# A change to a kernel

A Trainium2 kernel in raw Bass for eight cores. Each change is traced through the code before it is run; then its result is given, and at the end why.

## The inputs

The reference program's inputs, by name, type and shape, before any split over the cores:

~~~text
dense_ctx: float32 [2048, 16]
ids: int32 [2048, 32]
tbl_0: float32 [12500, 256]
tbl_1: float32 [1000, 256]
tbl_2: float32 [1250, 256]
tbl_3: float32 [12500, 256]
tbl_4: float32 [1250, 256]
tbl_5: float32 [1250, 256]
tbl_6: float32 [1000, 256]
tbl_7: float32 [12500, 256]
tbl_8: float32 [12500, 256]
tbl_9: float32 [1250, 256]
tbl_10: float32 [1250, 256]
tbl_11: float32 [1250, 256]
tbl_12: float32 [1250, 256]
tbl_13: float32 [1250, 256]
tbl_14: float32 [1250, 256]
tbl_15: float32 [1250, 256]
tbl_16: float32 [1250, 256]
tbl_17: float32 [12500, 256]
tbl_18: float32 [1000, 256]
tbl_19: float32 [1250, 256]
tbl_20: float32 [12500, 256]
tbl_21: float32 [12500, 256]
tbl_22: float32 [1250, 256]
tbl_23: float32 [1000, 256]
tbl_24: float32 [1000, 256]
tbl_25: float32 [1000, 256]
tbl_26: float32 [1250, 256]
tbl_27: float32 [1250, 256]
tbl_28: float32 [1000, 256]
tbl_29: float32 [1250, 256]
tbl_30: float32 [1250, 256]
tbl_31: float32 [1000, 256]
W_top1: float32 [512, 512]
b_top1: float32 [512]
W_top2: float32 [512, 256]
b_top2: float32 [256]
W_top3: float32 [256, 1]
~~~

## The kernel

This version passes the check below.

~~~python
from contextlib import ExitStack
import concourse.bass as bass
from concourse import mybir
P = 128
F32 = mybir.dt.float32
F32R = mybir.dt.float32r
I32 = mybir.dt.int32
U32 = mybir.dt.uint32
ALU = mybir.AluOpType
ACT = mybir.ActivationFunctionType
CORES = 8
N_FEAT = 32
DEPTH = 256
HALVES = DEPTH // P
N_DENSE = 16
TILES = 2
ROWS = TILES * P
LOOKED = (1, 6, 18, 23, 24, 25)
N_LOOK = len(LOOKED)
GATHERED = tuple(f for f in range(N_FEAT) if f not in LOOKED)
F = len(GATHERED)
SLOTS = GATHERED + LOOKED
ROW_TILES = 8
CHUNKS = 2 * N_LOOK
CHUNK_TILES = ROW_TILES // 2
GATHERS = ROWS * F // P
UNITS = GATHERS // 2
UNIT = 2 * P
LAST_UNIT = UNITS - 1
SPLIT_FROM = 2
SPLIT_CHUNK = 2 * SPLIT_FROM
PART_RING = 3
assert UNITS * UNIT == ROWS * F
X_RING = 28
PACE = 320
ONEHOT_RING = 4
STAGES_KEPT = 4
QUAD = P // N_FEAT
Q = P // QUAD
QUADS = TILES * Q
GROUP = 4
GROUPS = QUADS // GROUP
TILE_GROUPS = Q // GROUP
K_TILES = 4
B = 8
BLOCKS = ((8, 0), (16, 0), (24, 0), (24, 16))
SQUARES = (8, 24)
EARLY_BLOCKS, LATE_BLOCKS = (1, 2), (0, 3)
T_COLUMNS = (slice(16, 24), slice(24, 32), slice(0, 16))
T_PIECES = len(T_COLUMNS)
WARM_FIRST, WARM_IDS, WARM_LAST = 28, 8, 8
TABLE_AT = (0, 1, 3, 5, 7, 9)
LOOK_AT = {TABLE_AT[n]: (2 * n, 2 * n + 1) for n in range(N_LOOK)}
DOTS_FROM = TABLE_AT[-1]
SPLIT_AT = {TABLE_AT[n - 2]: (2 * n, 2 * n + 1) for n in range(SPLIT_FROM, N_LOOK)}
QUADS_A_STEP = 5
def quads_until(step):
    if step < DOTS_FROM:
        return 0
    whole = UNIT * min(step, UNITS) // F // QUAD
    return whole if step >= UNITS else min(whole, QUADS_A_STEP * (step - DOTS_FROM + 1))
def groups_until(step):
    return quads_until(step) // GROUP
FIRST_DONE = next(step for step in range(UNITS) if quads_until(step) >= Q)
STAGES = (None, None, "turn", "layer1a", "layer1b", "layer2", "layer3")
FIRST_TILE_AT = {FIRST_DONE + k: what for k, what in enumerate(STAGES)}
LAYER1_PARTS = {"layer1a": (0, 1), "layer1b": (2, 3)}
def by_dve(u):
    if u <= DOTS_FROM:
        return u % 2 == 0
    if FIRST_DONE < u <= FIRST_DONE + 2:
        return False
    return u % 2 == 0 and u != LAST_UNIT
def copied_by_dve(u):
    return sum(by_dve(v) or v == LAST_UNIT for v in range(u))
def copied_by_act(u):
    return sum(not by_dve(v) for v in range(u))
HALF_QUADS = (UNIT * LAST_UNIT + P) // F // QUAD
def unit_spans(u, at=0, end=UNIT):
    spans = []
    while at < end:
        row, slot = divmod(UNIT * u + at, F)
        left = end - at
        if slot or left < F:
            piece = (at, row, 1, slot, min(F - slot, left))
        else:
            piece = (at, row, left // F, 0, F)
        spans.append(piece)
        at += piece[2] * piece[4]
    return spans
def row_places():
    return [(q // Q, Q * j + q % Q) for q in range(QUADS) for j in range(QUAD)]
def operand_rows():
    def row(a, b):
        i, m = sorted((SLOTS[a], SLOTS[b]))
        return i * (2 * N_FEAT - i - 1) // 2 + (m - i - 1)
    n_pairs = N_FEAT * (N_FEAT - 1) // 2
    rows = []
    for m0, i0 in BLOCKS:
        for m in range(m0, m0 + B):
            for i in range(i0, i0 + 2 * B):
                if m == i:
                    rows.append(n_pairs + B * SQUARES.index(m0) + m - m0)
                elif m0 <= i < m:
                    rows.append(row(i - B, m - B))
                else:
                    rows.append(row(i, m))
    assert sorted(rows) == list(range(n_pairs + N_DENSE))
    return rows
def build(nc, ids, ids_looked, joined, tables, dense, w1, b1, w2, b2, w3, y):
    H1, H2 = w1.shape[2], w2.shape[2]
    M1, M2 = H1 // P, H2 // P
    TABLE_P = tables[0].shape[0]
    TABLE_SPLIT = TABLE_P // 16 * 16
    with ExitStack() as ctx:
        def sb(name, shape, dt=F32):
            return ctx.enter_context(nc.sbuf_tensor(name, shape, dt))
        def ps(name, shape):
            return ctx.enter_context(nc.psum_tensor(name, shape, F32))
        def sem(name):
            return ctx.enter_context(nc.semaphore(name))
        ids_sb = sb("ids_sb", [P, 2, GATHERS], I32)
        rows_sb = sb("rows_sb", [P, GATHERS], U32)
        X = sb("X", [P, X_RING, DEPTH])
        pace = sb("pace", [P, PACE])
        XT = sb("XT", [P, HALVES, ROWS, N_FEAT])
        ids_row = XT[0:1, 0, 0:N_LOOK * ROWS // N_FEAT, :].bitcast(I32).rearrange("p b f -> p (b f)").rearrange("p (n r) -> p n r", n=N_LOOK)
        ids_f32 = sb("ids_f32", [1, N_LOOK, ROWS], F32R)
        ones = sb("ones", [1, P], F32R)
        ones_f32 = sb("ones_f32", [1, P])
        row_of = sb("row_of", [P, ROW_TILES])
        stage = [sb(f"stage{k}", [P, ROW_TILES, DEPTH]) for k in range(STAGES_KEPT)]
        def chunk_of(q):
            n, c = divmod(q, 2)
            return stage[n % STAGES_KEPT][0:TABLE_P, CHUNK_TILES * c:CHUNK_TILES * (c + 1), :]
        onehot = [sb(f"onehot{k}", [P, CHUNK_TILES, ROWS], F32R) for k in range(ONEHOT_RING)]
        part_hi = [sb(f"part_hi{k}", [P, CHUNK_TILES, DEPTH], F32R) for k in range(PART_RING)]
        part_lo = [sb(f"part_lo{k}", [P, CHUNK_TILES, DEPTH], F32R) for k in range(PART_RING)]
        Z = sb("Z", [P, N_FEAT, Q])
        T = sb("T", [P, 2, N_FEAT, N_FEAT // 2])
        TT = sb("TT", [P, K_TILES, P])
        h1 = sb("h1", [P, M1, P])
        h2 = sb("h2", [P, M2, P])
        y_sb = sb("y_sb", [1, TILES, P])
        dense_sb = sb("dense_sb", [P, TILES, N_DENSE])
        w1_sb = sb("w1_sb", [P, K_TILES, H1])
        w2_sb = sb("w2_sb", [P, M1, H2])
        w3_sb = sb("w3_sb", [P, M2])
        b1_sb = sb("b1_sb", [P, M1])
        b2_sb = sb("b2_sb", [P, M2])
        ident = sb("ident", [P, P])
        below = sb("below", [P, B, B])
        xt_ps = [ps(f"xt_ps{k}", [P, HALVES, UNIT]) for k in range(2)]
        dots_ps = [ps(f"dots_ps{k}", [P, GROUP, P]) for k in range(2)]
        def turned_rows(u, h):
            return xt_ps[u % 2][:, h, :]
        def last_rows(e, h):
            if e == 0:
                return xt_ps[LAST_UNIT % 2][:, h, 0:P]
            return (xt_ps[1 - LAST_UNIT % 2][:, 0, 0:P], banks[0][:, 0, :])[h]
        banks = [ps(f"bank{k}", [P, 4, P]) for k in range(4)]
        look_ps = [[banks[h][:, 2 * k:2 * k + 2, :].rearrange("p a b -> p (a b)") for h in range(HALVES)] for k in range(2)]
        PAIR_TILES = CHUNK_TILES // 2
        x_ps = [banks[2 + b][:, :, :].rearrange("p (r a) d -> p r (a d)", r=PAIR_TILES) for b in range(2)]
        turn_banks = [banks[0:3], [xt_ps[0][:, :, :].rearrange("p h (k b) -> p (h k) b", b=P),
                                   dots_ps[0],
                                   xt_ps[1][:, :, :].rearrange("p h (k b) -> p (h k) b", b=P)]]
        TURNED_AT = {EARLY_BLOCKS[0]: (0, 0), EARLY_BLOCKS[1]: (1, 0), LATE_BLOCKS[0]: (2, 0), LATE_BLOCKS[1]: (2, 1)}
        H2_BANK = (0, 1)
        Y_BANK = 2
        WARM_BANK = 3
        ids_ps = [dots_ps[n // 2 % 2][:, 2 * (n % 2):2 * (n % 2) + 2, :].rearrange("p a b -> p (a b)") for n in range(N_LOOK)]
        ID_PAIRS = (N_LOOK + 1) // 2
        ids_landed = sem("ids_landed")
        ids_row_landed = sem("ids_row_landed")
        ids_f32_ready = sem("ids_f32_ready")
        ones_ready = sem("ones_ready")
        ids_spread = sem("ids_spread")
        table_landed = [sem(f"table_landed{n}") for n in range(N_LOOK)]
        dense_landed = sem("dense_landed")
        w1_landed = sem("w1_landed")
        w2_landed = sem("w2_landed")
        small_landed = sem("small_landed")
        gathered = [sem(f"gathered{g}") for g in range(GATHERS)]
        paced = sem("paced")
        rows_ready = sem("rows_ready")
        row_of_ready = sem("row_of_ready")
        onehot_ready = sem("onehot_ready")
        looked_up = sem("looked_up")
        hi_ready = sem("hi_ready")
        x_staged = sem("x_staged")
        lo_ready = sem("lo_ready")
        looked_stored = sem("looked_stored")
        ident_zeroed = sem("ident_zeroed")
        ident_ready = sem("ident_ready")
        below_ready = sem("below_ready")
        turned = sem("turned")
        xt_by_dve = sem("xt_by_dve")
        xt_by_act = sem("xt_by_act")
        dots_done = sem("dots_done")
        z_by_dve = sem("z_by_dve")
        z_by_act = sem("z_by_act")
        z_turned = sem("z_turned")
        squares_set = sem("squares_set")
        t_ready = sem("t_ready")
        c_turned = sem("c_turned")
        tt_by_dve = sem("tt_by_dve")
        tt_by_act = sem("tt_by_act")
        h1_summed = sem("h1_summed")
        h1_by_act = sem("h1_by_act")
        h1_by_dve = sem("h1_by_dve")
        h2_summed = sem("h2_summed")
        h2_by_act = sem("h2_by_act")
        h2_by_dve = sem("h2_by_dve")
        y_summed = sem("y_summed")
        y_ready = sem("y_ready")
        y_stored = sem("y_stored")
        block = ctx.enter_context(nc.Block())
        @block.sync
        def _(sp):
            def load_table(n):
                if n >= STAGES_KEPT:
                    assert n - STAGES_KEPT < SPLIT_FROM
                    sp.wait_ge(looked_up, 2 * HALVES * (n - STAGES_KEPT + 1))
                for rows in (slice(0, TABLE_SPLIT), slice(TABLE_SPLIT, TABLE_P)):
                    sp.dma_start(stage[n % STAGES_KEPT][rows, :, :], tables[n][rows, :, :]).then_inc(table_landed[n], 16)
            sp.dma_start(ids_sb[:, :, :], ids).then_inc(ids_landed, 16)
            sp.dma_start(ids_row[:, :, :], ids_looked).then_inc(ids_row_landed, 16)
            for n in range(N_LOOK):
                load_table(n)
            sp.dma_start(dense_sb[:, :, :], dense).then_inc(dense_landed, 16)
            sp.dma_start(w1_sb[:, :, :], w1).then_inc(w1_landed, 16)
            sp.dma_start(w2_sb[:, :, :], w2).then_inc(w2_landed, 16)
            sp.dma_start(b1_sb[:, :], b1).then_inc(small_landed, 16)
            sp.dma_start(b2_sb[:, :], b2).then_inc(small_landed, 16)
            sp.dma_start(w3_sb[:, :], w3).then_inc(small_landed, 16)
            sp.wait_ge(y_ready, TILES)
            sp.dma_start(y, y_sb[:, :, :].rearrange("o t b -> o (t b)")).then_inc(y_stored, 16)
            sp.wait_ge(y_stored, 16)
        @block.gpsimd
        def _(pool):
            pool.iota(row_of[:, :], pattern=[[1, ROW_TILES]], base=0, channel_multiplier=ROW_TILES,
                      allow_small_or_imprecise_dtypes=True).then_inc(row_of_ready, 1)
            pool.memset(ones_f32[:, :], 1.0).then_inc(ones_ready, 1)
            pool.memset(ident[:, :], 0.0).then_inc(ident_zeroed, 1)
            pool.wait_ge(ident_zeroed, 1)
            pool.affine_select(out=ident[:, :], in_=ident[:, :], compare_op=ALU.not_equal, fill=1.0,
                               base=0, pattern=[[-1, P]], channel_multiplier=1).then_inc(ident_ready, 1)
            pool.memset(below[:, :, :], 1.0).then_inc(below_ready, 1)
            pool.wait_ge(below_ready, 1)
            pool.affine_select(out=below[:, :, :], in_=below[:, :, :], compare_op=ALU.is_gt, fill=0.0, base=0,
                               pattern=[[1, B], [-1, B]], channel_multiplier=0).then_inc(below_ready, 1)
            pool.wait_ge(rows_ready, 1)
            for g in range(GATHERS):
                if g > 0:
                    if g >= X_RING and g % 2 == 0:
                        pool.wait_ge(turned, (g - X_RING) // 2 + 1)
                    pool.memset(pace[:, :], 0.0).then_inc(paced, 1)
                    pool.wait_ge(paced, g)
                pool.indirect_dma_start(
                    X[:, g % X_RING, :], None, joined, bass.IndirectOffsetOnAxis(rows_sb[:, g:g + 1], 0)
                ).then_inc(gathered[g], 16)
        @block.tensor
        def _(pe):
            def wait_copied(u):
                if copied_by_dve(u):
                    pe.wait_ge(xt_by_dve, copied_by_dve(u))
                if copied_by_act(u):
                    pe.wait_ge(xt_by_act, copied_by_act(u))
            def turn_unit(u):
                if u >= 2:
                    wait_copied(u - 1)
                for e in range(2):
                    g = 2 * u + e
                    pe.wait_ge(gathered[g], 16)
                    for h in range(HALVES):
                        last = pe.transpose(turned_rows(u, h)[:, e * P:(e + 1) * P], X[:, g % X_RING, h * P:(h + 1) * P],
                                            ident[:, :])
                last.then_inc(turned, 1)
            def turn_half(e):
                if e == 0:
                    wait_copied(LAST_UNIT - 1)
                else:
                    wait_copied(LAST_UNIT)
                    pe.wait_ge(y_ready, 1)
                g = 2 * LAST_UNIT + e
                pe.wait_ge(gathered[g], 16)
                for h in range(HALVES):
                    last = pe.transpose(last_rows(e, h), X[:, g % X_RING, h * P:(h + 1) * P], ident[:, :])
                last.then_inc(turned, 1)
            def keep_warm(turns):
                for _ in range(turns):
                    pe.transpose(banks[WARM_BANK][:, 0, :], ident[:, :], ident[:, :])
            def spread_ids(pair):
                if pair >= 2:
                    pe.wait_ge(onehot_ready, 4 * (pair - 1))
                tables_left = min(2, N_LOOK - 2 * pair)
                pe.matmul(dots_ps[pair % 2][:, 0:2 * tables_left, :].rearrange("p a b -> p (a b)"), ones[:, :],
                          ids_f32[:, 2 * pair:2 * pair + tables_left, :].rearrange("p n b -> p (n b)"),
                          start=True, stop=True).then_inc(ids_spread, 1)
            def look_up(q):
                n, c = divmod(q, 2)
                if c == 0:
                    pe.wait_ge(table_landed[n], 32)
                pe.wait_ge(onehot_ready, q + 1)
                if n < SPLIT_FROM:
                    for h in range(HALVES):
                        if c == 0 and n > 0:
                            pe.wait_ge(looked_stored, HALVES * (n - 1) + h + 1)
                        for r in range(CHUNK_TILES):
                            last = pe.matmul(look_ps[n % 2][h], chunk_of(q)[:, r, h * P:(h + 1) * P],
                                             onehot[q % ONEHOT_RING][0:TABLE_P, r, :].bitcast(F32),
                                             start=(c == 0 and r == 0), stop=(c == 1 and r == CHUNK_TILES - 1))
                        last.then_inc(looked_up, 1)
                    return
                at = q - SPLIT_CHUNK
                for part, ready, count in ((part_hi, hi_ready, at + 1), (part_lo, lo_ready, 2 * at + 2)):
                    pe.wait_ge(ready, count)
                    for h in range(HALVES):
                        if c == 0 and part is part_hi:
                            pe.wait_ge(looked_stored, HALVES * (n - 1) + h + 1)
                        for r in range(CHUNK_TILES):
                            last = pe.matmul(look_ps[n % 2][h], part[q % PART_RING][0:TABLE_P, r, h * P:(h + 1) * P],
                                             onehot[q % ONEHOT_RING][0:TABLE_P, r, :],
                                             start=(c == 0 and part is part_hi and r == 0),
                                             stop=(c == 1 and part is part_lo and r == CHUNK_TILES - 1))
                        if part is part_lo:
                            last.then_inc(looked_up, 1)
            def dots(first, end):
                for q in range(first, end):
                    g, place = divmod(q, GROUP)
                    if q == 0:
                        pe.wait_ge(looked_stored, HALVES * N_LOOK)
                    if g >= 2 and place == 0:
                        pe.wait_ge(z_by_dve, g - 1)
                        pe.wait_ge(z_by_act, g - 1)
                    for h in range(HALVES):
                        rows = XT[:, h, QUAD * q:QUAD * (q + 1), :].rearrange("p b f -> p (b f)")
                        last = pe.matmul(dots_ps[g % 2][:, place, :], rows, rows,
                                         start=(h == 0), stop=(h == HALVES - 1))
                    if place == GROUP - 1:
                        last.then_inc(dots_done, 1)
            def turn_c(t, blocks):
                if t > 0:
                    pe.wait_ge(y_ready, t)
                for k in blocks:
                    bank, place = TURNED_AT[k]
                    m0, i0 = BLOCKS[k]
                    if k in EARLY_BLOCKS:
                        pe.wait_ge(z_turned, T_PIECES * t + EARLY_BLOCKS.index(k) + 1)
                    else:
                        pe.wait_ge(t_ready, t + 1)
                    pe.transpose(turn_banks[t][bank][:, place, :], T[:, i0 // (2 * B), m0:m0 + B, :].rearrange("p m i -> p (m i)"),
                                 ident[:, :]).then_inc(c_turned, 1)
            def layer1(t, m, blocks):
                for k in blocks:
                    if k in EARLY_BLOCKS:
                        pe.wait_ge(tt_by_act, len(EARLY_BLOCKS) * t + EARLY_BLOCKS.index(k) + 1)
                    else:
                        pe.wait_ge(tt_by_dve, t + 1)
                    last = pe.matmul(banks[m][:, m, :], w1_sb[:, k, m * P:(m + 1) * P], TT[:, k, :],
                                     start=(k == EARLY_BLOCKS[0]), stop=(k == LATE_BLOCKS[-1]))
                if LATE_BLOCKS[-1] in blocks:
                    last.then_inc(h1_summed, 1)
            def layer2(t):
                for k in range(M1):
                    if k == 0:
                        pe.wait_ge(h1_by_dve, M1 // 2 * t + 1)
                    pe.wait_ge((h1_by_act, h1_by_dve)[k % 2], M1 // 2 * t + k // 2 + 1)
                    for m in range(M2):
                        last = pe.matmul(banks[H2_BANK[m]][:, m, :], w2_sb[:, k, m * P:(m + 1) * P], h1[:, k, :],
                                         start=(k == 0), stop=(k == M1 - 1))
                        if k == M1 - 1:
                            last.then_inc(h2_summed, 1)
            def layer3(t):
                for k in range(M2):
                    pe.wait_ge((h2_by_act, h2_by_dve)[k], t + 1)
                    last = pe.matmul(banks[Y_BANK][0:1, 3, :], w3_sb[:, k:k + 1], h2[:, k, :],
                                     start=(k == 0), stop=(k == M2 - 1))
                last.then_inc(y_summed, 1)
            pe.wait_ge(ident_ready, 1)
            keep_warm(WARM_FIRST)
            pe.wait_ge(ids_f32_ready, 2)
            for pair in range(2):
                spread_ids(pair)
            keep_warm(WARM_IDS)
            for step in range(UNITS):
                for q in LOOK_AT.get(step, ()):
                    look_up(q)
                    if q % 4 == 3 and q // 4 + 2 < ID_PAIRS:
                        spread_ids(q // 4 + 2)
                if step != LAST_UNIT:
                    turn_unit(step)
                else:
                    turn_half(0)
                if quads_until(step) > quads_until(step - 1):
                    wait_copied(step)
                    dots(quads_until(step - 1), quads_until(step))
                what = FIRST_TILE_AT.get(step)
                if what == "turn":
                    turn_c(0, EARLY_BLOCKS + LATE_BLOCKS)
                if what == "layer1a":
                    pe.wait_ge(w1_landed, 16)
                    pe.wait_ge(w2_landed, 16)
                    pe.wait_ge(small_landed, 48)
                for m in LAYER1_PARTS.get(what, ()):
                    layer1(0, m, EARLY_BLOCKS + LATE_BLOCKS)
                if what == "layer2":
                    layer2(0)
                if what == "layer3":
                    layer3(0)
            pe.wait_ge(xt_by_dve, copied_by_dve(LAST_UNIT) + 1)
            dots(quads_until(UNITS - 1), HALF_QUADS)
            turn_half(1)
            pe.wait_ge(xt_by_dve, copied_by_dve(LAST_UNIT) + 2)
            pe.wait_ge(xt_by_act, copied_by_act(UNITS))
            dots(HALF_QUADS, QUADS)
            keep_warm(WARM_LAST)
            turn_c(TILES - 1, EARLY_BLOCKS)
            for k in EARLY_BLOCKS:
                for m in range(M1):
                    layer1(TILES - 1, m, (k,))
                    if k == EARLY_BLOCKS[1] and m == 0:
                        turn_c(TILES - 1, LATE_BLOCKS)
            for m in range(M1):
                layer1(TILES - 1, m, LATE_BLOCKS)
            layer2(TILES - 1)
            layer3(TILES - 1)
        def copy_turned(engine_copy, u):
            for at, row, rows, slot, slots in unit_spans(u):
                done = engine_copy(XT[:, :, row:row + rows, slot:slot + slots],
                                   xt_ps[u % 2][:, :, at:at + rows * slots].rearrange("p h (b f) -> p h b f", f=slots))
            return done
        def copy_last_turned(engine_copy, e, h):
            for at, row, rows, slot, slots in unit_spans(LAST_UNIT, e * P, (e + 1) * P):
                done = engine_copy(XT[:, h, row:row + rows, slot:slot + slots],
                                   last_rows(e, h)[:, at - e * P:at - e * P + rows * slots].rearrange("p (b f) -> p b f", f=slots))
            return done
        def copy_dots(engine_copy, g, samples):
            first = GROUP * g % Q
            for j in samples:
                own = slice(N_FEAT * j, N_FEAT * (j + 1))
                done = engine_copy(Z[own, :, first:first + GROUP].rearrange("p m q -> p q m"), dots_ps[g % 2][own, :, own])
            return done
        @block.vector
        def _(dve):
            def make_onehot(q):
                n, c = divmod(q, 2)
                if c == 0:
                    dve.wait_ge(ids_spread, n // 2 + 1)
                if q >= ONEHOT_RING:
                    dve.wait_ge(looked_up, HALVES * (q - ONEHOT_RING + 1))
                rows = row_of[0:TABLE_P, CHUNK_TILES * c:CHUNK_TILES * (c + 1)].rearrange("p (r o) -> p r o", o=1)
                each = ids_ps[n][0:TABLE_P, :].rearrange("p (o b) -> p o b", o=1)
                shape = [TABLE_P, CHUNK_TILES, ROWS]
                dve.tensor_tensor(onehot[q % ONEHOT_RING][0:TABLE_P, :, :], each.broadcast_to(shape), rows.broadcast_to(shape),
                                  ALU.is_equal).then_inc(onehot_ready, 1)
            def make_lo(q):
                at = q - SPLIT_CHUNK
                if at >= PART_RING:
                    dve.wait_ge(looked_up, HALVES * (q - PART_RING + 1))
                dve.wait_ge(hi_ready, at + 1)
                for b in range(2):
                    tiles = slice(PAIR_TILES * b, PAIR_TILES * (b + 1))
                    dve.wait_ge(x_staged, 2 * at + b + 1)
                    dve.tensor_tensor(part_lo[q % PART_RING][0:TABLE_P, tiles, :], x_ps[b][0:TABLE_P],
                                      part_hi[q % PART_RING][0:TABLE_P, tiles, :].bitcast(F32),
                                      ALU.subtract).then_inc(lo_ready, 1)
            def group_dots(g):
                dve.wait_ge(dots_done, g + 1)
                copy_dots(dve.tensor_copy, g, range(0, QUAD // 2)).then_inc(z_by_dve, 1)
            def turn_z(t):
                dve.wait_ge(z_by_dve, TILE_GROUPS * (t + 1))
                dve.wait_ge(z_by_act, TILE_GROUPS * (t + 1))
                if t > 0:
                    dve.wait_ge(c_turned, K_TILES * t)
                for columns in T_COLUMNS:
                    dve.transpose(T[:, :, columns, :].rearrange("p c m i -> p m c i"), Z[:, columns, :]).then_inc(z_turned, 1)
                if t == 0:
                    dve.wait_ge(below_ready, 2)
                    dve.wait_ge(dense_landed, 16)
                dve.wait_ge(z_turned, T_PIECES * (t + 1))
                def square(m):
                    return T[:, m // (2 * B), m:m + B, m % (2 * B):m % (2 * B) + B]
                for m in SQUARES:
                    done = dve.copy_predicated(square(m), below[:, :, :].bitcast(U32), square(m - B))
                done.then_inc(squares_set, 1)
                dve.wait_ge(squares_set, t + 1)
                for s, m in enumerate(SQUARES):
                    half = T[:, m // (2 * B), :, :].rearrange("p m i -> p (m i)")
                    at = m * 2 * B + m % (2 * B)
                    diagonal = half[:, at:at + (B - 1) * (2 * B + 1) + 1:2 * B + 1]
                    done = dve.tensor_copy(diagonal, dense_sb[:, t, B * s:B * s + B])
                done.then_inc(t_ready, 1)
            def operand(t):
                dve.wait_ge(c_turned, K_TILES * (t + 1))
                dve.tensor_copy(TT[:, 0:K_TILES:3, :], turn_banks[t][2][:, 0:2, :]).then_inc(tt_by_dve, 1)
            def relu1(t, m):
                dve.wait_ge(h1_summed, M1 * t + m + 1)
                dve.tensor_scalar(h1[:, m, :], banks[m][:, m, :], b1_sb[:, m:m + 1], 0.0,
                                  ALU.add, ALU.max).then_inc(h1_by_dve, 1)
            def relu2(t):
                m = 1
                dve.wait_ge(h2_summed, M2 * t + m + 1)
                dve.tensor_scalar(h2[:, m, :], banks[H2_BANK[m]][:, m, :], b2_sb[:, m:m + 1], 0.0,
                                  ALU.add, ALU.max).then_inc(h2_by_dve, 1)
            dve.wait_ge(ids_landed, 16)
            dve.tensor_tensor(rows_sb[:, :], ids_sb[:, 0, :], ids_sb[:, 1, :], ALU.add).then_inc(rows_ready, 1)
            dve.wait_ge(row_of_ready, 1)
            for q in range(ONEHOT_RING):
                make_onehot(q)
            for step in range(UNITS):
                if by_dve(step):
                    dve.wait_ge(turned, step + 1)
                    copy_turned(dve.tensor_copy, step).then_inc(xt_by_dve, 1)
                if step == LAST_UNIT:
                    dve.wait_ge(turned, UNITS)
                    for h in range(HALVES):
                        done = copy_last_turned(dve.tensor_copy, 0, h)
                    done.then_inc(xt_by_dve, 1)
                for q in LOOK_AT.get(step, ()):
                    if q + ONEHOT_RING < CHUNKS:
                        make_onehot(q + ONEHOT_RING)
                for q in SPLIT_AT.get(step, ()):
                    make_lo(q)
                for g in range(groups_until(step - 1), groups_until(step)):
                    group_dots(g)
                    if g == TILE_GROUPS - 1:
                        turn_z(0)
                what = FIRST_TILE_AT.get(step)
                if what == "turn":
                    operand(0)
                if what == "layer1a":
                    dve.wait_ge(small_landed, 48)
                for m in LAYER1_PARTS.get(what, ()):
                    if m % 2 == 1:
                        relu1(0, m)
                if what == "layer2":
                    relu2(0)
            dve.wait_ge(turned, UNITS + 1)
            copy_last_turned(dve.tensor_copy, 1, 0).then_inc(xt_by_dve, 1)
            for g in range(groups_until(UNITS - 1), GROUPS):
                group_dots(g)
            turn_z(TILES - 1)
            operand(TILES - 1)
            for m in range(1, M1, 2):
                relu1(TILES - 1, m)
            relu2(TILES - 1)
        @block.scalar
        def _(act):
            def copy(dst, src):
                return act.activation(dst, src, ACT.Copy)
            def make_hi(q):
                at = q - SPLIT_CHUNK
                act.wait_ge(table_landed[q // 2], 32)
                if at >= PART_RING:
                    act.wait_ge(looked_up, HALVES * (q - PART_RING + 1))
                copy(part_hi[q % PART_RING][0:TABLE_P], chunk_of(q)).then_inc(hi_ready, 1)
                for b in range(2):
                    if at > 0:
                        act.wait_ge(lo_ready, 2 * (at - 1) + b + 1)
                    copy(x_ps[b][0:TABLE_P], chunk_of(q)[:, PAIR_TILES * b:PAIR_TILES * (b + 1), :]).then_inc(x_staged, 1)
            def store_looked(n):
                for h in range(HALVES):
                    act.wait_ge(looked_up, HALVES * (2 * n + 1) + h + 1)
                    copy(XT[:, h, :, F + n], look_ps[n % 2][h]).then_inc(looked_stored, 1)
            def group_dots(g):
                act.wait_ge(dots_done, g + 1)
                if g == TILE_GROUPS:
                    act.wait_ge(z_turned, T_PIECES)
                copy_dots(copy, g, range(QUAD // 2, QUAD)).then_inc(z_by_act, 1)
            def operand(t):
                for e, k in enumerate(EARLY_BLOCKS):
                    act.wait_ge(c_turned, K_TILES * t + e + 1)
                    copy(TT[:, k, :], turn_banks[t][e][:, 0, :]).then_inc(tt_by_act, 1)
            def relu1(t, m):
                act.wait_ge(h1_summed, M1 * t + m + 1)
                act.activation(h1[:, m, :], banks[m][:, m, :], ACT.Relu,
                               bias=b1_sb[:, m:m + 1]).then_inc(h1_by_act, 1)
            def relu2(t):
                m = 0
                act.wait_ge(h2_summed, M2 * t + m + 1)
                act.activation(h2[:, m, :], banks[H2_BANK[m]][:, m, :], ACT.Relu,
                               bias=b2_sb[:, m:m + 1]).then_inc(h2_by_act, 1)
            def out(t):
                act.wait_ge(y_summed, t + 1)
                copy(y_sb[:, t, :], banks[Y_BANK][0:1, 3, :]).then_inc(y_ready, 1)
            act.wait_ge(ones_ready, 1)
            copy(ones[:, :], ones_f32[:, :]).then_inc(ids_f32_ready, 1)
            act.wait_ge(ids_row_landed, 16)
            copy(ids_f32[:, :, :], ids_row[:, :, :]).then_inc(ids_f32_ready, 1)
            for step in range(UNITS):
                for q in LOOK_AT.get(step, ()):
                    if q % 2 == 1:
                        store_looked(q // 2)
                if step != LAST_UNIT and not by_dve(step):
                    act.wait_ge(turned, step + 1)
                    copy_turned(copy, step).then_inc(xt_by_act, 1)
                for q in SPLIT_AT.get(step, ()):
                    make_hi(q)
                for g in range(groups_until(step - 1), groups_until(step)):
                    group_dots(g)
                what = FIRST_TILE_AT.get(step)
                if what == "turn":
                    operand(0)
                if what == "layer1a":
                    act.wait_ge(small_landed, 48)
                for m in LAYER1_PARTS.get(what, ()):
                    if m % 2 == 0:
                        relu1(0, m)
                if what == "layer2":
                    relu2(0)
                if what == "layer3":
                    out(0)
            act.wait_ge(turned, UNITS + 1)
            copy_last_turned(copy, 1, 1).then_inc(xt_by_act, 1)
            for g in range(groups_until(UNITS - 1), GROUPS):
                group_dots(g)
            operand(TILES - 1)
            for m in range(0, M1, 2):
                relu1(TILES - 1, m)
            relu2(TILES - 1)
            out(TILES - 1)
def kernel(**inputs):
    import numpy as np
    import concourse.bacc as bacc
    from concourse.bass_utils import run_bass_kernel_spmd
    nc = bacc.Bacc("TRN2", target_bir_lowering=False, num_devices=1)
    per_core = [{} for _ in range(CORES)]
    def given(name, parts):
        parts = [np.ascontiguousarray(a) for a in parts]
        for arrays, a in zip(per_core, parts):
            arrays[name] = a
        return nc.dram_tensor(name, parts[0].shape, mybir.dt.from_np(parts[0].dtype), kind="ExternalInput").ap()
    def same(name, a):
        return given(name, [np.ascontiguousarray(a)] * CORES)
    joined = [np.asarray(inputs[f"tbl_{f}"]) for f in GATHERED]
    before = np.cumsum([0] + [t.shape[0] for t in joined[:-1]]).astype(np.int32)
    def pairs(a):
        return a.reshape(GATHERS, P).T
    ids_in = np.asarray(inputs["ids"])
    assert ids_in.shape[0] == CORES * ROWS
    ids = ids_in[:, list(GATHERED)].reshape(CORES, ROWS, F)
    before = pairs(np.broadcast_to(before, (ROWS, F)))
    ids = given("ids", [np.stack([pairs(ids[c]), before], axis=1) for c in range(CORES)])
    ids_looked = given("ids_looked", list(ids_in[:, list(LOOKED)].reshape(CORES, ROWS, N_LOOK).transpose(0, 2, 1)[:, None]))
    joined = same("joined", np.concatenate(joined, axis=0))
    tables = [np.asarray(inputs[f"tbl_{f}"]) for f in LOOKED]
    tables = [same(f"tbl_{f}", t.reshape(-1, ROW_TILES, DEPTH)) for f, t in zip(LOOKED, tables)]
    tile, lane = np.array(row_places()).T
    dense_in = np.asarray(inputs["dense_ctx"]).reshape(CORES, ROWS, N_DENSE)
    dense = np.empty((CORES, P, TILES, N_DENSE), dense_in.dtype)
    dense[:, lane, tile] = dense_in
    dense = given("dense_ctx", list(dense))
    def by_partition(w):
        return w.reshape(-1, P, w.shape[1]).transpose(1, 0, 2)
    w1 = same("w1", by_partition(np.asarray(inputs["W_top1"])[operand_rows()]))
    b1 = same("b1", np.asarray(inputs["b_top1"]).reshape(-1, P).T)
    w2 = same("w2", by_partition(np.asarray(inputs["W_top2"])))
    b2 = same("b2", np.asarray(inputs["b_top2"]).reshape(-1, P).T)
    w3 = same("w3", np.asarray(inputs["W_top3"]).reshape(-1, P).T)
    y = nc.dram_tensor("y", (1, ROWS), F32, kind="ExternalOutput").ap()
    build(nc, ids, ids_looked, joined, tables, dense, w1, b1, w2, b2, w3, y)
    result = run_bass_kernel_spmd(nc, per_core, core_ids=list(range(CORES)))
    y = np.stack([r["y"][0] for r in result.results])
    return y[:, tile * P + lane].reshape(-1, 1)
~~~

## The check

Each version is built for the chip and then run in the instruction-level simulator with its race detector on. The run must end, and the outputs must be finite and agree with the reference within bounds. A version can fail by a data race, a semaphore race, a deadlock, NaN or inf, wrong values, a read of memory that it has not written, or a refusal by the build. The simulator fills memory that was never written with NaN and refuses most reads of bytes that still belong to an earlier tile. The race detector takes semaphore waits and drains, with what follows from them, as order. Queue order serves between TensorE's matmuls and transposes, except in the row-tile case below; on another engine it does not order a compute instruction's write after an earlier compute instruction's read, whatever the distance. It also counts as data races, when nothing orders them, two engines on one PSUM bank and 32-partition quadrant, reads included; two matmuls from different row tiles of one tiling mode into one bank and quadrant; and two Pool instructions in which different Q7 cores both read or both write the same 16 partitions, the cores being counted from each operand's start partition. A wait on an engine's compute instruction covers its earlier compute instructions. Most reads of SBUF or PSUM bytes last written under another tensor's name are refused, padding included.

## Change 1, to the kernel above

~~~diff
--- before.py
+++ after.py
@@ -27,14 +27,14 @@
 UNITS = GATHERS // 2
 UNIT = 2 * P
 LAST_UNIT = UNITS - 1
-SPLIT_FROM = 2
+SPLIT_FROM = 1
 SPLIT_CHUNK = 2 * SPLIT_FROM
 PART_RING = 3
 assert UNITS * UNIT == ROWS * F
 X_RING = 28
 PACE = 320
 ONEHOT_RING = 4
-STAGES_KEPT = 4
+STAGE_RING = 8
 QUAD = P // N_FEAT
 Q = P // QUAD
 QUADS = TILES * Q
@@ -49,11 +49,15 @@
 T_COLUMNS = (slice(16, 24), slice(24, 32), slice(0, 16))
 T_PIECES = len(T_COLUMNS)
 WARM_FIRST, WARM_IDS, WARM_LAST = 28, 8, 8
-TABLE_AT = (0, 1, 3, 5, 7, 9)
-LOOK_AT = {TABLE_AT[n]: (2 * n, 2 * n + 1) for n in range(N_LOOK)}
-DOTS_FROM = TABLE_AT[-1]
-SPLIT_AT = {TABLE_AT[n - 2]: (2 * n, 2 * n + 1) for n in range(SPLIT_FROM, N_LOOK)}
+FIRST_CHUNKS = 3
+LOOK_AT = {0: tuple(range(FIRST_CHUNKS)), **{step: (FIRST_CHUNKS + step - 1,) for step in range(1, CHUNKS - FIRST_CHUNKS + 1)}}
+DOTS_FROM = CHUNKS - FIRST_CHUNKS
+ONEHOTS_AHEAD = 2
 QUADS_A_STEP = 5
+def copied_at(step):
+    if step < DOTS_FROM:
+        return (step - 1,) if step > 0 else ()
+    return (step - 1, step) if step == DOTS_FROM else (step,)
 def quads_until(step):
     if step < DOTS_FROM:
         return 0
@@ -129,10 +133,9 @@
         ones = sb("ones", [1, P], F32R)
         ones_f32 = sb("ones_f32", [1, P])
         row_of = sb("row_of", [P, ROW_TILES])
-        stage = [sb(f"stage{k}", [P, ROW_TILES, DEPTH]) for k in range(STAGES_KEPT)]
+        stage = [sb(f"stage{k}", [P, CHUNK_TILES, DEPTH]) for k in range(STAGE_RING)]
         def chunk_of(q):
-            n, c = divmod(q, 2)
-            return stage[n % STAGES_KEPT][0:TABLE_P, CHUNK_TILES * c:CHUNK_TILES * (c + 1), :]
+            return stage[q % STAGE_RING][0:TABLE_P, :, :]
         onehot = [sb(f"onehot{k}", [P, CHUNK_TILES, ROWS], F32R) for k in range(ONEHOT_RING)]
         part_hi = [sb(f"part_hi{k}", [P, CHUNK_TILES, DEPTH], F32R) for k in range(PART_RING)]
         part_lo = [sb(f"part_lo{k}", [P, CHUNK_TILES, DEPTH], F32R) for k in range(PART_RING)]
@@ -176,7 +179,7 @@
         ids_f32_ready = sem("ids_f32_ready")
         ones_ready = sem("ones_ready")
         ids_spread = sem("ids_spread")
-        table_landed = [sem(f"table_landed{n}") for n in range(N_LOOK)]
+        chunk_landed = [sem(f"chunk_landed{q}") for q in range(CHUNKS)]
         dense_landed = sem("dense_landed")
         w1_landed = sem("w1_landed")
         w2_landed = sem("w2_landed")
@@ -218,16 +221,21 @@
         block = ctx.enter_context(nc.Block())
         @block.sync
         def _(sp):
-            def load_table(n):
-                if n >= STAGES_KEPT:
-                    assert n - STAGES_KEPT < SPLIT_FROM
-                    sp.wait_ge(looked_up, 2 * HALVES * (n - STAGES_KEPT + 1))
+            def load_chunk(q):
+                n, c = divmod(q, 2)
+                if q >= STAGE_RING:
+                    freed = q - STAGE_RING
+                    if freed < SPLIT_CHUNK:
+                        sp.wait_ge(looked_up, HALVES * (freed + 1))
+                    else:
+                        sp.wait_ge(x_staged, 2 * (freed - SPLIT_CHUNK + 1))
                 for rows in (slice(0, TABLE_SPLIT), slice(TABLE_SPLIT, TABLE_P)):
-                    sp.dma_start(stage[n % STAGES_KEPT][rows, :, :], tables[n][rows, :, :]).then_inc(table_landed[n], 16)
+                    sp.dma_start(stage[q % STAGE_RING][rows, :, :],
+                                 tables[n][rows, CHUNK_TILES * c:CHUNK_TILES * (c + 1), :]).then_inc(chunk_landed[q], 16)
             sp.dma_start(ids_sb[:, :, :], ids).then_inc(ids_landed, 16)
             sp.dma_start(ids_row[:, :, :], ids_looked).then_inc(ids_row_landed, 16)
-            for n in range(N_LOOK):
-                load_table(n)
+            for q in range(CHUNKS):
+                load_chunk(q)
             sp.dma_start(dense_sb[:, :, :], dense).then_inc(dense_landed, 16)
             sp.dma_start(w1_sb[:, :, :], w1).then_inc(w1_landed, 16)
             sp.dma_start(w2_sb[:, :, :], w2).then_inc(w2_landed, 16)
@@ -300,8 +308,7 @@
                           start=True, stop=True).then_inc(ids_spread, 1)
             def look_up(q):
                 n, c = divmod(q, 2)
-                if c == 0:
-                    pe.wait_ge(table_landed[n], 32)
+                pe.wait_ge(chunk_landed[q], 32)
                 pe.wait_ge(onehot_ready, q + 1)
                 if n < SPLIT_FROM:
                     for h in range(HALVES):
@@ -510,19 +517,20 @@
             for q in range(ONEHOT_RING):
                 make_onehot(q)
             for step in range(UNITS):
-                if by_dve(step):
-                    dve.wait_ge(turned, step + 1)
-                    copy_turned(dve.tensor_copy, step).then_inc(xt_by_dve, 1)
+                for q in LOOK_AT.get(step, ()):
+                    if ONEHOT_RING <= q + ONEHOTS_AHEAD < CHUNKS:
+                        make_onehot(q + ONEHOTS_AHEAD)
+                    if q >= SPLIT_CHUNK:
+                        make_lo(q)
+                for u in copied_at(step):
+                    if by_dve(u):
+                        dve.wait_ge(turned, u + 1)
+                        copy_turned(dve.tensor_copy, u).then_inc(xt_by_dve, 1)
                 if step == LAST_UNIT:
                     dve.wait_ge(turned, UNITS)
                     for h in range(HALVES):
                         done = copy_last_turned(dve.tensor_copy, 0, h)
                     done.then_inc(xt_by_dve, 1)
-                for q in LOOK_AT.get(step, ()):
-                    if q + ONEHOT_RING < CHUNKS:
-                        make_onehot(q + ONEHOT_RING)
-                for q in SPLIT_AT.get(step, ()):
-                    make_lo(q)
                 for g in range(groups_until(step - 1), groups_until(step)):
                     group_dots(g)
                     if g == TILE_GROUPS - 1:
@@ -552,7 +560,7 @@
                 return act.activation(dst, src, ACT.Copy)
             def make_hi(q):
                 at = q - SPLIT_CHUNK
-                act.wait_ge(table_landed[q // 2], 32)
+                act.wait_ge(chunk_landed[q], 32)
                 if at >= PART_RING:
                     act.wait_ge(looked_up, HALVES * (q - PART_RING + 1))
                 copy(part_hi[q % PART_RING][0:TABLE_P], chunk_of(q)).then_inc(hi_ready, 1)
@@ -591,13 +599,16 @@
             copy(ids_f32[:, :, :], ids_row[:, :, :]).then_inc(ids_f32_ready, 1)
             for step in range(UNITS):
                 for q in LOOK_AT.get(step, ()):
-                    if q % 2 == 1:
-                        store_looked(q // 2)
-                if step != LAST_UNIT and not by_dve(step):
-                    act.wait_ge(turned, step + 1)
-                    copy_turned(copy, step).then_inc(xt_by_act, 1)
-                for q in SPLIT_AT.get(step, ()):
-                    make_hi(q)
+                    if q >= SPLIT_CHUNK:
+                        make_hi(q)
+                    if q > 0 and q % 2 == 0:
+                        store_looked(q // 2 - 1)
+                for u in copied_at(step):
+                    if u == DOTS_FROM:
+                        store_looked(N_LOOK - 1)
+                    if u != LAST_UNIT and not by_dve(u):
+                        act.wait_ge(turned, u + 1)
+                        copy_turned(copy, u).then_inc(xt_by_act, 1)
                 for g in range(groups_until(step - 1), groups_until(step)):
                     group_dots(g)
                 what = FIRST_TILE_AT.get(step)
~~~

### Trace

1. Hunks in order.
 - Constants: `SPLIT_FROM` 2→1, so `SPLIT_CHUNK` is 2; `STAGE_RING = 8` replaces `STAGES_KEPT`.
 - Schedule: `LOOK_AT` becomes {0:(0,1,2), 1:(3,), …, 9:(11,)}; `DOTS_FROM` = 12−3 = 9; `ONEHOTS_AHEAD = 2`; `copied_at`; `TABLE_AT` and `SPLIT_AT` go.
 - `stage`: eight half-size buffers indexed by chunk, with `chunk_of` to match.
 - `chunk_landed[12]` replaces `table_landed[6]`.
 - SP: `load_chunk`, with waits on `looked_up` or `x_staged`.
 - PE `look_up`: waits `chunk_landed[q]` per chunk.
 - DVE: one-hot and lo work come before the unit copies, which trail one step at steps below `DOTS_FROM`.
 - ACT `make_hi`: waits `chunk_landed[q]`.
 - ACT loop: `make_hi` comes before `store_looked`, then the trailing copies.

2. Space and shapes. Stage was 4 × 8 × 256 × 4 = 32,768 bytes a partition and is now 8 × 4 × 256 × 4 = 32,768. `chunk_of` is a `[TABLE_P, 4, 256]` view, and the DMA takes `tables[n][rows, 4c:4c+4, :]`, which has the same shape. Nothing grows except six semaphores. Closed.

3. Is the stage ring reused too early? Chunk 8 takes slot 0, with freed = 0 < 2, so SP waits `looked_up` ≥ 2, meaning both halves of `look_up(0)`. Chunk 9 waits for 4, which covers `look_up(1)`. Chunk 10 takes slot 2 and waits `x_staged` ≥ 2. Chunk 2 is read only by ACT, in the hi copy and then two x copies; the second x copy makes the count 2, and a wait on it covers the earlier copies. Chunk 11 waits for 4. PE never reads stage for split chunks, since it uses `part_hi` and `part_lo`. Closed by `sp.wait_ge(x_staged, 2 * (freed - SPLIT_CHUNK + 1))`.

4. Do the one-hots come in order and fit? Before the loop, 0 to 3 are made. At step 0, q=0 and q=1 give 2 and 3, which are below `ONEHOT_RING` and skipped; q=2 makes 4 after `looked_up` ≥ 2. Step 1 makes 5 after `looked_up` ≥ 4. Step 7 (q=9) makes 11 after `looked_up` ≥ 16, that is, after `look_up(7)`. q=10 and q=11 give 12 and 13, which are skipped. Each wait names the previous user of its slot. One-hot 8 (n=4) waits `ids_spread` ≥ 3; pair 2 is spread after `look_up(3)` at step 1, while one-hot 8 is made at step 4. Closed.

5. Part ring and lo. `make_lo(2)` is at=0 and waits `hi_ready` ≥ 1 and `x_staged` ≥ 1, 2. `make_lo(5)` is at=3 and waits `looked_up` ≥ 2·(5−3+1) = 6, which is `look_up(2)`, the last user of slot 2. At q=11 the wait is 18, which is `look_up(8)`. PE for q=2 waits `hi_ready` ≥ 1 and `lo_ready` ≥ 2; for q=11 it waits 10 and 20. The counts agree.

6. Could the new order block? At step 0 ACT runs `make_hi(2)` with no need of PE, then `store_looked(0)` on `looked_up` 3 and 4. PE reaches 4 with chunks 0 and 1, then needs `looked_stored` 1 and 2 for table 1. At step s, DVE makes lo for q=s+2 and then copies unit s−1, which waits `turned` ≥ s; PE reached that at the end of step s−1. PE's `turn_unit(u)` calls `wait_copied(u-1)`, which needs units up to u−2, copied at engine step u−1. At step 9 ACT runs `make_hi(11)`, copies nothing for unit 8 (even, so DVE's), then runs `store_looked(5)` and copies unit 9. PE's `dots` at that step needs units up to 8 and `looked_stored` 12, all of which come earlier than anything PE must still give. No cycle appears.

7. The look banks. `look_ps[0]` and `look_ps[1]` of one half share `banks[h]`. Table 1's first matmul with `start` in `banks[h]` waits `looked_stored` ≥ h+1, so ACT's read of that bank is over. At table 0, the third `looked_up` increment frees `banks[0]` while PE goes on in `banks[1]`; no bank is shared. Closed by `pe.wait_ge(looked_stored, HALVES * (n - 1) + h + 1)`.

8. Who else uses the x banks? `x_ps[b]` is `banks[2 + b]`, so `x_ps[1]` is `banks[3]`, and `WARM_BANK = 3`. PE's `keep_warm(WARM_FIRST)` and `keep_warm(WARM_IDS)` write `banks[WARM_BANK][:, 0, :]` on all 128 partitions, 28 and then 8 transposes, before the step loop. What places ACT's first write of `x_ps[1]` after those writes?

9. ACT's waits up to that write, in full: `ones_ready` 1, `ids_row_landed` 16, then in the loop at step 0. q=0 fails both tests (0 ≥ 2 and q > 0). q=1 fails both (1 ≥ 2, and it is odd). q=2 enters `make_hi(2)`, where at=0: it waits `chunk_landed[2]` ≥ 32; `if at >= PART_RING` is false, and `if at > 0` is false for both b. It then copies to `part_hi[2]`, `x_ps[0]` and `x_ps[1]`. `ones_ready` comes from Pool; the other two come from SP's DMAs, and `load_chunk(2)` has no wait because 2 < 8. None of these follows any PE instruction.

10. The other direction: PE waits `ids_f32_ready` ≥ 2 from ACT, which puts ACT's two id copies before the WARM_IDS transposes, not the x copies. PE's first wait on something later than the x copies is inside `look_up(2)`, after both `keep_warm` calls. So neither order exists between the warm transposes and the ACT write to `banks[3]`.

11. In the earlier version the first `make_hi` came after `store_looked(0)`, whose wait `looked_up` ≥ 4 stood behind PE's matmuls, and the warm transposes precede those in TensorE program order. The new loop puts `make_hi(q)` ahead of `store_looked(q // 2 - 1)` and so drops that cover. The Trainium skill's PSUM page says that a TensorE write and a ScalarE write on one bank and quadrant at once is a collision, even at disjoint columns. Here even the columns overlap: the warm transposes take columns 0 to 127, and `x_ps[1]` covers all 512.

12. Does `x_ps[0]` (`banks[2]`) share the fault? PE's first use of `banks[2]` is `turn_c` for the first tile, long after the look-ups; that one is clear. Later ACT writes to `banks[3]` follow `store_looked(0)` and are ordered. The final `keep_warm(WARM_LAST)` follows all dots, hence all look-ups.

13. Forecast. The slot counts and progress hold, and no refusal shows. The fault is ACT's `copy(x_ps[b]…)` for q=2 in `banks[3]`, unordered with the `keep_warm` transposes. It is independent of timing for a detector that takes waits as order, and it stands early in the run. The expected failure is a data race as a PSUM bank conflict.

Verdict before the run: it fails with a data race (chance of passing: 4 in 100).

### Result

The version failed with a data race.

~~~text
PsumBankConflict: PSUM bank conflict (core 0): Activation WRITE(bank3) and the earlier PE WRITE(bank3) both use PSUM bank 7, partitions 0-31, and nothing orders them: the earlier instruction is PE instruction #38 and engine Activation is only synchronized with PE instructions through #0.
Prior Instruction I-415 :  PE Matmult out=[dt.float32@bank3_set:[[512, 128], [1, 128]]] in=[dt.float32@ident_set:[[128, 128], [1, 128]], dt.float32@ident_set:[[128, 128], [1, 128]]] start_tensor_calc=True stop_tensor_calc=True is_transpose=True tile_size=(128, 128) tile_position=(0, 0) 
Current Instruction I-1418 : ACT Activation out=[dt.float32@bank3_set:[[512, 125], [1, 512]]] in=[dt.float32@stage2_set+512:[[1024, 125], [1, 512]], 0, 1, 0] func=ActivationFunctionType.Copy  update:S[x_staged]++1
~~~

## Trying a fix

Steps 8 to 11 found this. PE instruction #38 matches the last warm transpose (28 + 2 spreads + 8), the Activation write is the `x_ps[1]` copy, and PSUM bank 7 is `bank3`. The first x copies need a PE count raised after `keep_warm(WARM_IDS)`; the first `looked_up` supplies it.

~~~diff
--- before.py
+++ after.py
@@ -565,4 +565,6 @@
                     act.wait_ge(looked_up, HALVES * (q - PART_RING + 1))
                 copy(part_hi[q % PART_RING][0:TABLE_P], chunk_of(q)).then_inc(hi_ready, 1)
+                if at == 0:
+                    act.wait_ge(looked_up, 1)
                 for b in range(2):
                     if at > 0:
~~~

The first `looked_up` is raised by a matmul of `look_up(0)`, which follows all 36 early warm transposes in TensorE order, so the wait orders them before both x copies. Progress holds: `look_up(0)` is not a split chunk and needs only its landed chunk and one-hot 0, nothing later from ACT. Later x copies come after this wait. The remaining risk is a second fault hidden behind the early stop; the ring counts show none. Chance of passing: 91 in 100.

The patched version passed the check.

The run confirms that the wait orders the write to `banks[3]`; the patched version was not run on a chip. The patch cures the fault with more order than needed. "The first x copies need a PE count" is too wide: the `x_ps[1]` copy needs it, while `x_ps[0]` is in `banks[2]`. Both lose their overlap with `look_up(0)`'s first-half matmuls. A semaphore on the last `WARM_IDS` transpose, waited on before b=1, would be narrower.

## Why change 1 failed

The deciding rule is the Trainium skill's PSUM page: accesses by two engines to one bank and quadrant must be kept apart. Before the change, `act.wait_ge(looked_up, …)` in `store_looked(0)` stood ahead of the first `make_hi`.

On a chip, overlap would raise `PSUM_COLLISION` and mostly drop the ACT write; a transpose landing after the copy would also spoil `x_ps`. Whether the timing meets there is not run.

The trace in hindsight. Steps 8 to 11 decided it, and they hold. Recounted: chunk 10 waits `x_staged` 2, one-hot 11 waits `looked_up` 16, lo for q=11 waits `looked_up` 18, and PE waits `lo_ready` 20 there. The run showed no second fault. The patched version keeps the stage ring, one-hot order and trailing copies of steps 3 to 7, so under this check they hold; step 12's `WARM_LAST` in bank 3 passes too.

To carry over. When an engine's work is moved ahead of a wait, list every PSUM bank that work touches and find which remaining wait orders it against every other engine's accesses there, reads and dummy warm-up transposes included.
